# Start-up of the attention phase: timing of the first group's row maxima, its row DMAs shared between two queues, a shorter first lead of score units, and the order of cuts and sums in the early groups

A Trainium2 kernel in raw Bass, reviewed for correctness before it was run.

## The reference

~~~python
import numpy as np
import jax
import jax.numpy as jnp
def _softmax(x, axis=-1):
    return jax.nn.softmax(x, axis=axis)
def _gelu(x):
    return jax.nn.gelu(x, approximate=True)
def _silu(x):
    return jax.nn.silu(x)
def _sigmoid(x):
    return jax.nn.sigmoid(x)
def _layernorm(x, axis=-1, eps=1e-05):
    m = jnp.mean(x, axis=axis, keepdims=True)
    v = jnp.var(x, axis=axis, keepdims=True)
    return (x - m) / jnp.sqrt(v + eps)
def _scatter_add(tgt, idx, src, axis=0):
    return tgt.at[idx].add(src)
def _segment_sum(src, seg, n):
    return jax.ops.segment_sum(src, seg, n)
kernel_name = 'mk_macaron_d1_jaxref_r8_e3f896'
def setup_inputs(seed: int=0):
    np.random.seed(seed)
    _w = jnp.asarray
    def _L0_attn_setup():
        import jax, jax.numpy as jnp
        import numpy as np
        B, S, HID = (2, 256, 128)
        NH = 16
        HD = HID // NH
        BASE = 10000.0
        def rotate_half(x):
            x1, x2 = jnp.split(x, 2, axis=-1)
            return jnp.concatenate((-x2, x1), axis=-1)
        key = jax.random.key(seed)
        ks = jax.random.split(key, 9)
        sc = 1.0 / np.sqrt(HID)
        inp = {'x': jax.random.normal(ks[0], (B, S, HID), dtype=jnp.float32), 'wq': jax.random.normal(ks[1], (HID, HID), dtype=jnp.float32) * sc, 'bq': jnp.zeros((HID,), dtype=jnp.float32), 'wk': jax.random.normal(ks[2], (HID, HID), dtype=jnp.float32) * sc, 'bk': jnp.zeros((HID,), dtype=jnp.float32), 'wv': jax.random.normal(ks[3], (HID, HID), dtype=jnp.float32) * sc, 'bv': jnp.zeros((HID,), dtype=jnp.float32), 'wo': jax.random.normal(ks[4], (HID, HID), dtype=jnp.float32) * sc, 'bo': jnp.zeros((HID,), dtype=jnp.float32)}
        return inp
    _L0_attn_in = _L0_attn_setup()
    def _L0_ffn_setup():
        import jax, jax.numpy as jnp
        import numpy as np
        EPS = 1e-06
        LN_EPS = 1e-05
        def _absmean_core(W):
            gamma = jnp.mean(jnp.abs(W)) + EPS
            Ws = W / gamma
            Wq = jnp.sign(Ws) * jnp.minimum(jnp.round(jnp.abs(Ws)), 1.0)
            return (Wq, gamma)
        @jax.custom_vjp
        def absmean(W):
            return _absmean_core(W)[0]
        def _absmean_fwd(W):
            Wq, gamma = _absmean_core(W)
            return (Wq, gamma)
        def _absmean_bwd(gamma, g):
            return (g / gamma,)
        absmean.defvjp(_absmean_fwd, _absmean_bwd)
        def layernorm(x, w, b, eps=LN_EPS):
            mu = jnp.mean(x, axis=-1, keepdims=True)
            var = jnp.mean((x - mu) ** 2, axis=-1, keepdims=True)
            return (x - mu) * jax.lax.rsqrt(var + eps) * w + b
        key = jax.random.key(seed)
        k1, k2, k3 = jax.random.split(key, 3)
        d, h = (128, 512)
        B, T = (8, 256)
        return {'x': jax.random.normal(k1, (B, T, d), jnp.float32), 'W_fc': jax.random.normal(k2, (h, d), jnp.float32), 'ln_w': jnp.ones((h,), jnp.float32), 'ln_b': jnp.zeros((h,), jnp.float32), 'W_proj': jax.random.normal(k3, (d, h), jnp.float32)}
    _L0_ffn_in = _L0_ffn_setup()
    _d = {'L0_attn_x': _L0_attn_in['x'], 'L0_attn_wq': _L0_attn_in['wq'], 'L0_attn_bq': _L0_attn_in['bq'], 'L0_attn_wk': _L0_attn_in['wk'], 'L0_attn_bk': _L0_attn_in['bk'], 'L0_attn_wv': _L0_attn_in['wv'], 'L0_attn_bv': _L0_attn_in['bv'], 'L0_attn_wo': _L0_attn_in['wo'], 'L0_attn_bo': _L0_attn_in['bo'], 'L0_ffn_W_fc': _L0_ffn_in['W_fc'], 'L0_ffn_ln_w': _L0_ffn_in['ln_w'], 'L0_ffn_ln_b': _L0_ffn_in['ln_b'], 'L0_ffn_W_proj': _L0_ffn_in['W_proj']}
    _x0 = _d['L0_attn_x']
    _d['L0_attn_x'] = jax.random.normal(jax.random.fold_in(jax.random.key(seed), 1), (1, 2048, 128), dtype=_x0.dtype)
    del _x0
    return _d
def reference(L0_attn_x, L0_attn_wq, L0_attn_bq, L0_attn_wk, L0_attn_bk, L0_attn_wv, L0_attn_bv, L0_attn_wo, L0_attn_bo, L0_ffn_W_fc, L0_ffn_ln_w, L0_ffn_ln_b, L0_ffn_W_proj):
    def _L0_attn_ref(x, wq, bq, wk, bk, wv, bv, wo, bo):
        import jax, jax.numpy as jnp
        import numpy as np
        B, S, HID = (2, 256, 128)
        NH = 16
        HD = HID // NH
        BASE = 10000.0
        def rotate_half(x):
            x1, x2 = jnp.split(x, 2, axis=-1)
            return jnp.concatenate((-x2, x1), axis=-1)
        b, s, _ = x.shape
        def proj(w, bias):
            return (x @ w.T + bias).reshape(b, s, NH, HD).transpose(0, 2, 1, 3)
        q = proj(wq, bq)
        k = proj(wk, bk)
        v = proj(wv, bv)
        inv_freq = 1.0 / BASE ** (jnp.arange(0, HD, 2, dtype=jnp.float32) / HD)
        t = jnp.arange(s, dtype=jnp.float32)
        freqs = jnp.einsum('i,j->ij', t, inv_freq)
        emb = jnp.concatenate((freqs, freqs), axis=-1)
        cos = jnp.cos(emb)[None, None]
        sin = jnp.sin(emb)[None, None]
        q = q * cos + rotate_half(q) * sin
        k = k * cos + rotate_half(k) * sin
        scores = jnp.einsum('bhqd,bhkd->bhqk', q, k) / np.sqrt(HD).astype(np.float32)
        attn = jax.nn.softmax(scores, axis=-1)
        out = jnp.einsum('bhqk,bhkd->bhqd', attn, v)
        out = out.transpose(0, 2, 1, 3).reshape(b, s, HID)
        return out @ wo.T + bo
    def _L0_ffn_ref(x, W_fc, ln_w, ln_b, W_proj):
        import jax, jax.numpy as jnp
        import numpy as np
        EPS = 1e-06
        LN_EPS = 1e-05
        def _absmean_core(W):
            gamma = jnp.mean(jnp.abs(W)) + EPS
            Ws = W / gamma
            Wq = jnp.sign(Ws) * jnp.minimum(jnp.round(jnp.abs(Ws)), 1.0)
            return (Wq, gamma)
        @jax.custom_vjp
        def absmean(W):
            return _absmean_core(W)[0]
        def _absmean_fwd(W):
            Wq, gamma = _absmean_core(W)
            return (Wq, gamma)
        def _absmean_bwd(gamma, g):
            return (g / gamma,)
        absmean.defvjp(_absmean_fwd, _absmean_bwd)
        def layernorm(x, w, b, eps=LN_EPS):
            mu = jnp.mean(x, axis=-1, keepdims=True)
            var = jnp.mean((x - mu) ** 2, axis=-1, keepdims=True)
            return (x - mu) * jax.lax.rsqrt(var + eps) * w + b
        h = jnp.einsum('btd,hd->bth', x, absmean(W_fc))
        h = jax.nn.gelu(h, approximate=False)
        h = layernorm(h, ln_w, ln_b)
        return jnp.einsum('bth,dh->btd', h, absmean(W_proj))
    x = L0_attn_x
    x = x + 0.5 * _L0_ffn_ref(_layernorm(x, axis=-1), L0_ffn_W_fc, L0_ffn_ln_w, L0_ffn_ln_b, L0_ffn_W_proj)
    x = x + _L0_attn_ref(_layernorm(x, axis=-1), L0_attn_wq, L0_attn_bq, L0_attn_wk, L0_attn_bk, L0_attn_wv, L0_attn_bv, L0_attn_wo, L0_attn_bo)
    x = x + 0.5 * _L0_ffn_ref(_layernorm(x, axis=-1), L0_ffn_W_fc, L0_ffn_ln_w, L0_ffn_ln_b, L0_ffn_W_proj)
    return x
_drawn_inputs = setup_inputs
def setup_inputs(seed=0):
    import zlib
    import numpy as np
    out = dict(_drawn_inputs(seed))
    spreads = {'L0_attn_bq': (0.0, 0.8),
     'L0_attn_bk': (0.0, 0.8),
     'L0_attn_bv': (0.0, 0.8),
     'L0_attn_bo': (0.0, 0.8),
     'L0_ffn_ln_w': (1.0, 0.2),
     'L0_ffn_ln_b': (0.0, 0.1)}
    factors = {'L0_attn_wq': 8.0, 'L0_attn_wk': 8.0, 'L0_attn_wv': 3.562, 'L0_attn_wo': 3.195}
    for name, (base, spread) in spreads.items():
        noise = np.random.default_rng([zlib.crc32(name.encode()), seed]).standard_normal(out[name].shape)
        drawn = base * np.exp(spread * noise) if base else spread * noise
        out[name] = jnp.asarray(drawn.astype(out[name].dtype))
    for name, factor in factors.items():
        out[name] = (out[name] * factor).astype(out[name].dtype)
    return out
~~~

## The kernel before

This version passed the check below.

Parts that the change does not touch are left out, as marked.

~~~python
from contextlib import ExitStack
import numpy as np
import concourse.bass as bass
from concourse import mybir
F32 = mybir.dt.float32
BF16 = mybir.dt.bfloat16
ALU = mybir.AluOpType
ACT = mybir.ActivationFunctionType
AX = mybir.AxisListType
P = 128
S = 2048
D = 128
H = 512
NH = 16
HD = D // NH
NT = S // P
CT = 4
NC = NT // CT
CS = CT * P
KH = H // P
LN_EPS = 1e-5
ABS_EPS = 1e-6
Q_PART = (0, 1, 0, 1, 2, 0)
K_PART = (0, 1, 1, 0, 0, 2)
HR = 64
R_QK = len(Q_PART) * HD
R_ALL = R_QK + 3
PAIRS = NH // 2
SCALE = float(1.0 / np.sqrt(np.float32(HD)))
VW = 2 * HD
VCOLS = NH * VW + 32 - VW
A_STEP = CT * NC
B_STEP = 2 * NT
QH = CS // 2
PV_LAG = 2
LEAD_FIRST = 31
LEAD = 25
LEAD_STEP = 64
CUTS_FIRST = 11
FILL_FROM = 8
FILL_MORE = 14
PRING = 16
NG = NC * PAIRS
UNITS = NG * A_STEP
TOP_AT = 1
CUT_AT = 3
REC_AT = 6
OUT_AT = 2
ROW_DMAS = 4
OD_DMAS = 4
TURNS = ((0, 0), (1, 0), (0, 1), (1, 1), (0, 2), (0, 3), (1, 2), (1, 3))
ORDER = [(g, q, kb) for g, kb in TURNS for q in range(CT)]
ORDER += [(g, u % CT, u // CT) for g in range(2, NG) for u in range(A_STEP)]
LAST_OF = [max(n for n, (of, _, _) in enumerate(ORDER) if of == g) for g in range(NG)]
WIDE_FROM = (2 * (UNITS - LEAD) + 3) // 4 * 4
WIDE = 5
WIDE_OUT_AT = 6
LATE = {(NG - 2, 19): ("O", 0), (NG - 2, 23): ("O", 1), (NG - 2, 31): ("O", 2),
        (NG - 1, 11): ("F", 0), (NG - 1, 15): ("F", 1), (NG - 1, 23): ("F", 2), (NG - 1, 27): ("H", 0)}
WARM = 7
W_DMAS = 9
QK_SEQ = ("K0", "Q0", "K1", "K2", "K3")
UNIT_SEQ = (("K0", 0), ("K0", 1), ("Q0", 0), ("Q0", 1), ("K1", 0), ("K1", 1), ("K2", 0), ("Q1", 0),
            ("K2", 1), ("Q1", 1), ("K3", 0), ("K3", 1), ("Q2", 0), ("Q2", 1), ("Q3", 0), ("Q3", 1))
UNIT_BANK = (3, 2, 3, 2, 2, 3, 7, 4, 5, 6, 4, 6, 7, 4, 6, 7)
XT_BANK = (2, 3, 2, 3, 2, 3, 6, 7)
V_BANK = (4, 5, 5, 5)
PLACE_SEQ = (("K0", 0), ("Q0", 0), ("K0", 1), ("Q0", 1), ("K1", 0), ("K1", 1), ("K2", 0), ("K2", 1), ("K3", 0), ("K3", 1))
PLACE_BANK = (4, 6, 4, 6, 4, 6, 4, 6, 4, 6)
PARTS = 3
Q_STEPS = 3
Q_DMAS = len(Q_PART)
C_EXP = 3
C_ONE = 1
C_RING = PRING // 2
def rope_tables():
    inv = (1.0 / 10000.0 ** (np.arange(0, HD, 2, dtype=np.float32) / np.float32(HD))).astype(np.float32)
    ang = (np.arange(S, dtype=np.float32)[:, None] * inv[None, :]).astype(np.float32).astype(np.float64)
    cos = np.concatenate([np.cos(ang), np.cos(ang)], 1)
    sin = np.concatenate([-np.sin(ang), np.sin(ang)], 1)
    both = np.stack([cos, sin], 0).astype(np.float32)
    both = np.broadcast_to(both.reshape(2, S, 1, HD), (2, S, NH, HD)).reshape(2, S, P)
    return np.ascontiguousarray(both.transpose(2, 0, 1))
def macaron(nc, x, wq, bq, wk, bk, wv, bv, wo, bo, w_fc, ln_w, ln_b, w_proj, out):
    rope_dram = nc.inline_tensor(rope_tables(), name="rope_tables").ap()
    q_dram = nc.dram_tensor("q_bounce", [NC - 1, P, 3, CS], BF16, kind="Internal").ap()
    k_dram = nc.dram_tensor("part_bounce", [len(QK_SEQ), P // 2, 3, CS], BF16, kind="Internal").ap()
    ones_dram = nc.inline_tensor(np.full((3, PAIRS // 2, S // 2), 0x3F803F80, np.uint32).view(np.float32), name="ones_rows").ap()
    recip_dram = nc.dram_tensor("recip_bounce", [NC - 1, P, CS // HD], F32, kind="Internal").ap()
    with ExitStack() as ctx:
        def sb(name, shape, dt=F32):
            return ctx.enter_context(nc.sbuf_tensor(name, shape, dt))
        def sem(name):
            return ctx.enter_context(nc.semaphore(name))
        ps = ctx.enter_context(nc.psum_tensor("ps", [P, 8, 512], F32))
        psb = ps[:, :, :].bitcast(BF16)
        FC, TP = 0, 7
        PR = (4, 6)
        TB, MB, WB = 4, 5, 6
        A0, EXP, PO = 0, (4, 5, 7), 6
        X = sb("X", [P, NT, D])
        X1 = sb("X1", [P, NT, D])
        X2 = sb("X2", [P, NT, D])
        Y = X1
        XB = sb("XB", [P, NT, D])
        ring = sb("ring", [P, PRING, CS])
        hid = (ring[:, 0:KH, :], ring[:, 3 * KH:4 * KH, :])
        sq = ring[:, KH:2 * KH, :]
        sqsum = ring[:, 2 * KH:2 * KH + 2, :]
        XT = ring[:, 2 * KH + 2:2 * KH + 4, :]
        xn = sb("xn", [P, 2, CT, D])
        st = sb("st", [P, NT, 6])
        mv = sb("mv", [P, NT, 2])
        ve = sb("ve", [P, NT])
# ... lines 115 to 143 left out
        WT = sb("WT", [P, 2, D])
        WQK = sb("WQK", [P, 2, 2, D])
# ... lines 146 to 159 left out
        KT = sb("KT", [P, PAIRS, S], BF16)
        QT = sb("QT", [P, PAIRS, S], BF16)
        XF = QT[:, 0:2, :].rearrange("p j n -> p (j n)").bitcast(F32)
        OT = X[:, :, :].rearrange("p t d -> p (t d)")
        OD = rope[:, :, 0:2 * CS].rearrange("p k (c n) -> p c k n", c=2)
# ... lines 165 to 172 left out
        mp = sb("mp", [P, 2, 32], BF16)
        mrow = sb("mrow", [P, 2, 32], BF16)
        outT = sb("outT", [P, 2, QH])
        dense = sb("dense", [P, 2, CS // HD])
# ... lines 177 to 238 left out
        q_in = [[sem(f"q_in{h}_{c}") for c in range(1, NC)] for h in range(2)]
        m_in = [[sem(f"m_in{h}_{j}") for j in range(PAIRS)] for h in range(2)]
        a_ready = sem("a_ready")
        a_free = sem("a_free")
# ... lines 243 to 248 left out
        mp_ready = sem("mp_ready")
        rows_ready = sem("rows_ready")
        o_out = [[sem(f"o_out{h}_{x}") for x in range(2)] for h in range(2)]
        od_rec = sem("od_rec")
        rec_out = sem("rec_out")
        rec_in = sem("rec_in")
        ot_ready = sem("ot_ready")
        turned = sem("turned")
        taken = sem("taken")
        o_ready = sem("o_ready")
        y_ready = sem("y_ready")
        y_out = sem("y_out")
        y_half = sem("y_half")
        block = ctx.enter_context(nc.Block())
        def row_slots(h, j, c, a):
            to = QT[HR * h + R_QK:HR * h + R_ALL, j, c * CS:(c + 1) * CS]
            return to.rearrange("r (q a n) -> r q a n", q=CT, a=4)[:, :, a, :]
        def sum_rows(h, kind, half, g):
            j, c = g % PAIRS, g // PAIRS
            r, to = 64 * h + 32 * half + HD * kind, 64 * h + HD * j
            if kind and c < NC - 1:
                n = HD // 2
                return (dense[to + n * half:to + n * (half + 1), c % 2, :],
                        outT[r:r + 1, g % 2, :].rearrange("r (x n) -> r x n", x=n))
            return (OD[to:to + HD, c % 2, kind, half * QH:(half + 1) * QH], outT[r:r + HD, g % 2, :])
        def q_slots(h, c, r):
            at = q_dram[c - 1].rearrange("(j h d) s n -> h d j s n", h=2, d=HD)
            return QT[HR * h + HD * r:HR * h + HD * (r + 1), :, c * CS:(c + 1) * CS], at[h][:, :, Q_PART[r], :]
        def half_slots(h, s, r):
            n, c = "QK".index(QK_SEQ[s][0]), int(QK_SEQ[s][1])
            at = k_dram[s].rearrange("(j h d) s n -> h d j s n", h=2, d=HD)
            return ((QT, KT)[n][HR * h + HD * r:HR * h + HD * (r + 1), PAIRS // 2:PAIRS, c * CS:(c + 1) * CS],
                    at[h][:, :, (Q_PART, K_PART)[n][r], :])
        def unit_bank(x, k):
            return UNIT_BANK[UNIT_SEQ.index((x, k))]
        def unit_emptied(x, k):
            before = UNIT_SEQ[:UNIT_SEQ.index((x, k)) + 1]
            if x in QK_SEQ:
                return unit_turned, sum(y in QK_SEQ for y, _ in before)
            return unit_kept, sum(y not in QK_SEQ for y, _ in before)
        def place_emptied(x, par):
            return place_ev, PLACE_SEQ.index((x, par)) + 1
        def place_bank(x, par):
            return PLACE_BANK[PLACE_SEQ.index((x, par))]
        def fc_bank(n, k):
            return FC + ((n * KH + k) % 2 if n < NC else k)
        def hid_of(n):
            return hid[n % 2 if n < NC else 0]
        def late_tiles(bank):
            return ps[:, bank, :].rearrange("p (t d) -> p t d", t=CT)
        def o_tiles(c):
            return late_tiles(A0 + c % 2 if c < NC - 1 else TP)
        def f_tiles(c):
            return late_tiles((A0 + 1, A0, A0 + 1, PR[0])[c])
        def exp_bank(n):
            if n < WIDE_FROM:
                return EXP[n % C_EXP]
            i = (n - WIDE_FROM) % WIDE
            return EXP[(WIDE_FROM + i) % C_EXP] if i < C_EXP else A0 + i - 1
        def chunk(t, c):
            return t[:, bass.ds(c * CT, CT), :]
        @block.sync
        def _(sp):
            tokens = x.rearrange("a (t p) d -> p (a t) d", p=P)
            sp.dma_start(wfc_n[:, :, :], w_fc.rearrange("(k p) d -> p k d", p=P)).then_inc(wf_in, 16)
            sp.dma_start(X[:, 0:CT, :], tokens[:, 0:CT, :]).then_inc(x0_in, 16)
            sp.dma_start(wpj_n[:, :], w_proj).then_inc(wp_in, 16)
            sp.dma_start(X[:, CT:NT, :], tokens[:, CT:NT, :]).then_inc(x_in, 16)
            sp.wait_ge(x_in, 16)
            sp.wait_ge(w_in, 16 * W_DMAS)
            for n in range(2):
                sp.dma_start(rope[:, n, :], rope_dram[:, n, :]).then_inc(rope_in, 16)
            for h in range(2):
                sp.dma_start(KT[HR * h + R_QK:HR * h + R_ALL, PAIRS // 2:PAIRS, :].bitcast(F32), ones_dram).then_inc(k_ones_in, 16)
            def rows(g):
                j, c = g % PAIRS, g // PAIRS
                sp.wait_ge(rows_ready, g + 1)
                for a in range(4):
                    sp.dma_start(row_slots(0, j, c, a), mrow[32 * a:32 * a + 3 * CT, g % 2, :])\
                        .then_inc(m_in[0][j], 16)
            def sums(g):
                sp.wait_ge(po_free, g + C_ONE + 1)
                if g >= 2 * PAIRS and g % PAIRS == 0:
                    sp.wait_ge(ot_ready, g // PAIRS - 1)
                for kind in range(2):
                    for half in range(2):
                        to, at = sum_rows(0, kind, half, g)
                        sp.dma_start(to, at).then_inc(o_out[0][g % 2], 16)
            def spread(c):
                sp.wait_ge(od_rec, c + 1)
                sp.dma_start(recip_dram[c], dense[:, c % 2, :]).then_inc(rec_out, 16)
                sp.wait_ge(rec_out, 16 * (c + 1))
                whole = recip_dram[c].rearrange("(g s) n -> g (s n)", s=HD)
                sp.dma_start(OD[:, c % 2, 1, :], whole.unsqueeze(1).broadcast_to([NH, HD, CS])).then_inc(rec_in, 16)
            def q_bounce(c):
                sp.wait_ge(q_step, 7 * c)
                sp.dma_start(q_dram[c - 1], q_cut[:, :, :]).then_inc(q_out, 16)
            def q_scatter(c, first):
                sp.wait_ge(q_out, 16 * c)
                for r in range(first, first + Q_DMAS // 2):
                    to, at = q_slots(0, c, r)
                    sp.dma_start(to, at).then_inc(q_in[0][c - 1], 16)
            def half_bounce(s):
                sp.wait_ge(cut2, s + 1)
                sp.dma_start(k_dram[s], parts[s % PARTS][P // 2:P, :, :]).then_inc(half_out[s], 16)
            def half_scatter(s):
                sp.wait_ge(half_out[s], 16)
                for r in range(Q_DMAS):
                    to, at = half_slots(0, s, r)
                    sp.dma_start(to, at).then_inc(half_in[0][s], 16)
            half_bounce(0)
            half_bounce(1)
            half_scatter(0)
            half_scatter(1)
            for s in range(2, len(QK_SEQ)):
                half_bounce(s)
                half_scatter(s)
            rows(0)
            for g in range(NG):
                if g < CUTS_FIRST:
                    rows(g + 1)
                if g:
                    sums(g - 1)
                if CUTS_FIRST <= g < NG - 1:
                    rows(g + 1)
                if g > PAIRS and g % PAIRS == 3:
                    spread(g // PAIRS - 1)
                c = g // Q_STEPS
                if 1 <= c < NC:
                    if g % Q_STEPS == 0:
                        q_bounce(c)
                    else:
                        q_scatter(c, Q_DMAS // 2 * (g % Q_STEPS - 1))
            sums(NG - 1)
            y_rows = out.rearrange("a (t p) d -> p (a t) d", p=P)
            for c in range(NC - 1):
                sp.wait_ge(y_ready, c + 1)
                sp.dma_start(y_rows[:, c * CT:(c + 1) * CT, :], chunk(Y, c)).then_inc(y_out, 16)
            sp.wait_ge(y_half, 1)
            sp.dma_start(y_rows[:, NT - CT:NT - CT // 2, :], Y[:, NT - CT:NT - CT // 2, :]).then_inc(y_out, 16)
            sp.wait_ge(y_out, 16 * (NC + 1))
        @block.gpsimd
        def _(pool):
            g = nc.gpsimd
            for free, credit in ((p_ready, C_EXP), (pv_done, C_RING), (po_free, C_ONE)):
                pool.sem_inc(free, credit)
            g.memset(ident[:, :], 0.0)
            g.memset(identb[:, :], 0.0)
            g.memset(place[:, :, :, :, :], 0.0)
            g.memset(mp[:, :, :], 0.0).then_inc(ident0, 1)
            pool.wait_ge(ident0, 1)
            g.affine_select(out=ident[:, :], in_=ident[:, :], compare_op=ALU.not_equal, fill=1.0, base=0,
                            pattern=[[-1, P]], channel_multiplier=1).then_inc(made, 1)
# ... lines 402 to 461 left out
            def q_piece(c, piece):
# ... lines 463 to 469 left out
                elif piece == 1:
# ... lines 471 to 474 left out
                    g.tensor_tensor(a, a, b, ALU.add).then_inc(q_step, 1)
                else:
                    pool.wait_ge(q_step, done + 4)
                    g.tensor_tensor(q_cut[:, 1, :], a, q_cut[:, 0, :], ALU.subtract).then_inc(q_step, 1)
# ... lines 479 to 486 left out
            MSTEPS = 4
            def cut_max(i):
# ... lines 489 to 499 left out
                if i >= 2:
                    pool.wait_ge(rows_ready, i - 1)
                step(g.tensor_tensor(parts[:, :, 0, :], zero, whole, ALU.subtract))
                step(g.tensor_tensor(left, whole, parts[:, :, 0, :], ALU.add))
# ... lines 504 to 507 left out
            def rows(i):
                j, c = i % PAIRS, i // PAIRS
                pool.wait_ge(rows_ready, i + 1)
                for a in range(4):
                    g.dma_start(row_slots(1, j, c, a), mrow[32 * a + 3 * CT:32 * a + 6 * CT, i % 2, :])\
                        .then_inc(m_in[1][j], 16)
            def sums(i):
                pool.wait_ge(po_free, i + C_ONE + 1)
# ... lines 516 to 538 left out
            for i in range(NG):
                if i == NG - 1:
                    for c in range(NC - 1):
                        ln_scale(2, c, c)
                if i < CUTS_FIRST:
                    cut_max(i + 1)
                    rows(i + 1)
                if i:
                    sums(i - 1)
                if CUTS_FIRST <= i < NG - 1:
                    cut_max(i + 1)
                    rows(i + 1)
# ... lines 551 to 569 left out
        def _(dve):
# ... lines 571 to 580 left out
            def norm_rows(which, src, c, b):
# ... lines 582 to 585 left out
                for i in range(CT):
                    last = v.tensor_scalar(xl[:, c // 2, c % 2, i, :] if which == 2 else xn[:, n % 2, i, :], rows_of(src, c, i),
                                           mv[:, b * CT + i, 0:1], rs[:, b * CT + i:b * CT + i + 1],
                                           ALU.subtract, ALU.mult)
# ... lines 590 to 636 left out
            def add_squares(n):
                for k in range(1, KH):
# ... lines 639 to 641 left out
                    if k > 1:
                        dve.drain()
                    last = v.tensor_tensor(sqsum[:, n % 2, :], sqsum[:, n % 2, :] if k > 1 else sq[:, 0, :], sq[:, k, :],
                                           ALU.add)
                last.then_inc(sq_ready, 1)
# ... lines 647 to 709 left out
            norm1(0)
            update(1)
            stats1(1)
            dve.wait_ge(rope_in, 32)
            dve.wait_ge(xb_ready, NC)
            turned_half("K0", 0)
            turned_half("K0", 1)
            add_squares(2)
            norm1(1)
            turned_sum("K0")
            variance(2)
            turned_half("Q0", 0)
            rest("K0")
            update(2)
            turned_half("Q0", 1)
            stats1(2)
            turned_sum("Q0")
            add_squares(3)
            rest("Q0")
            last_part("K0")
            variance(3)
            turned_half("K1", 0)
            turned_half("K1", 1)
            update(3)
            turned_sum("K1")
            last_part("Q0")
            stats1(3)
            norm1(2)
            rest("K1")
            norm1(3)
            def row_max(n):
                g, q, kb = ORDER[n]
                bank = A0 + 2 * (n % 2)
                dve.wait_ge(a_ready, n + 1)
                v.tensor_reduce(mh[:, g % 2, :, q, kb], ps[:, bank:bank + 2, :], AX.X, ALU.max)\
                    .then_inc(a_free, 1)
            def whole_max(i):
                dve.wait_ge(a_free, LAST_OF[i] + 1)
                if i:
                    dve.wait_ge(mp_ready, i)
                v.tensor_reduce(top[:, :], mh[:, i % 2, :, :, :].rearrange("p h q n -> p (h q) n"), AX.X, ALU.max)\
                    .then_inc(top_ready, 1)
            def max_rows(i):
                dve.wait_ge(mp_ready, i + 1)
                if i >= 2:
                    for h in range(2):
                        dve.wait_ge(m_in[h][(i - 2) % PAIRS], 16 * ROW_DMAS * ((i - 2) // PAIRS + 1))
                v.transpose(mrow[:, i % 2, :], mp[:, i % 2, :]).then_inc(rows_ready, 1)
            def reciprocals(c):
                for h in range(2):
                    for x in range(2):
                        dve.wait_ge(o_out[h][x], 16 * OD_DMAS * (c + 1) * PAIRS // 2)
                sums = dense[:, c % 2, :] if c < NC - 1 else OD[:, c % 2, 1, :]
                v.reciprocal(sums, sums).then_inc(od_rec, 1)
            for n in range(UNITS):
                row_max(n)
                if n == 0:
                    last_part("K1")
                    turned_half("K2", 0)
                if n == 2:
                    turned_half("K2", 1)
                if n == 3:
                    turned_sum("K2")
                if n == 6:
                    rest("K2")
                    turned_half("K3", 0)
                if n == 8:
                    turned_half("K3", 1)
                if n == 9:
                    turned_sum("K3")
                    last_part("K2")
                if n == 12:
                    rest("K3")
                if n == 15:
                    last_part("K3")
                if n - TOP_AT in LAST_OF:
                    whole_max(LAST_OF.index(n - TOP_AT))
                if n - CUT_AT in LAST_OF:
                    max_rows(LAST_OF.index(n - CUT_AT))
                g, u = n // A_STEP, n % A_STEP
                if g > PAIRS and g % PAIRS == 3 and u == REC_AT:
                    reciprocals(g // PAIRS - 1)
            whole_max(NG - 1)
            max_rows(NG - 1)
            def take(c):
                dve.wait_ge(turned, c + 1)
                v.tensor_copy(XF[:, c * CS:(c + 1) * CS].rearrange("p (t d) -> p t d", t=CT), f_tiles(c)).then_inc(taken, 1)
            def output_chunk(c):
                dve.wait_ge(o_ready, c + 1)
                v.tensor_tensor(chunk(X2, c), o_tiles(c), chunk(X2, c), ALU.add).then_inc(x2_ready, 1)
                dve.wait_ge(x2_ready, c + 1)
                row_stats(X2, c, c)
            dve.wait_ge(x2_bias, NC)
            for c in range(NC - 1):
                output_chunk(c)
            dve.wait_ge(b_ready, (NG - 4) * B_STEP)
            for c in range(NC - 1):
                norm_rows(2, X2, c, c)
                if c:
                    take(c - 1)
            take(NC - 2)
            reciprocals(NC - 1)
            dve.wait_ge(od_rec, NC)
            v.tensor_tensor(OT[:, (NC - 1) * CS:NC * CS], OD[:, (NC - 1) % 2, 0, :], OD[:, (NC - 1) % 2, 1, :],
                            ALU.mult).then_inc(ot_ready, 1)
            add_squares(NC)
            output_chunk(NC - 1)
            variance(NC)
            norm_rows(2, X2, NC - 1, NC - 1)
            update(NC)
            add_squares(NC + 1)
            take(NC - 1)
            variance(NC + 1)
            update(NC + 1)
            add_squares(NC + 2)
            variance(NC + 2)
            add_squares(NC + 3)
            update(NC + 2)
            variance(NC + 3)
            update(NC + 3)
        @block.scalar
        def _(act):
            a = nc.scalar
            act.dma_start(lnw[:, :], ln_w.rearrange("(k p) -> p k", p=P), allow_slow_non_contiguous=True)\
                .then_inc(fold_w_in, 16)
            act.dma_start(lnb[:, :], ln_b.rearrange("(k p) -> p k", p=P), allow_slow_non_contiguous=True)\
                .then_inc(w_in, 16)
            for n, w in enumerate((wq, wk, wv, wo)):
                act.dma_start(w_n[:, n, :], w).then_inc(w_in, 16)
            for n, b in enumerate((bq, bk, bv, bo)):
                act.dma_start(biasB[:, n, :], b.partition_broadcast(P)).then_inc(w_in, 16)
            act.wait_ge(consts, 1)
            a.activation(table[:, 0:1], half_neg[:, 0:1], ACT.Gelu)
            act.wait_ge(consts, 2)
            chosen = stacked[:, :].rearrange("p (a h d) -> p a h d", a=2, h=2)
            for n in range(2):
                for r in range(len(Q_PART)):
                    to = place[:, n, (Q_PART, K_PART)[n][r], :, :].rearrange("p a (h n) -> p a h n", h=2)
                    a.copy(to[:, :, :, HD * r:HD * (r + 1)], chosen)
            half = HD // 2
            def set_up():
                act.wait_ge(w_in, 16 * W_DMAS)
                for k in range(KH):
                    a.activation(lnbB[:, k, :], ones[:, :], ACT.Copy, scale=lnb[:, k:k + 1])
                for n in range(2):
                    at, to = (t[:, n, :].rearrange("p (h d) -> p h d", d=HD) for t in (biasB, biasR))
                    a.copy(to[:, :, 0:half], at[:, :, half:HD])
                    a.copy(to[:, :, half:HD], at[:, :, 0:half])
                a.copy(wo_n[:, :].rearrange("p (h j d) -> p h j d", h=2, j=PAIRS),
                       w_n[:, 3, :].rearrange("p (j h d) -> p h j d", j=PAIRS, h=2)).then_inc(act_setup, 1)
            def take_xt(n):
                act.wait_ge(xt_done, n + 1)
                if n < NC:
                    a.copy(XF[:, n * CS:(n + 1) * CS], ps[:, XT_BANK[n], :]).then_inc(xt_ready, 1)
                else:
                    if n >= NC + 2:
                        c = n - NC - 2
# ... lines 867 to 869 left out
            def gelu(n, k):
                act.wait_ge(fc_ready, n * KH + k + 1)
                back = 2 if n < NC else 1
                if n >= back:
                    if k == 0:
# ... lines 875 to 917 left out
            def put(x, par):
                c, bank = int(x[1]), place_bank(x, par)
                act.wait_ge(placed, PLACE_SEQ.index((x, par)) + 1)
                at = ps[:, bank:bank + 2, :]
                if x[0] == "K":
                    a.activation(KT[:, par:par + 3:2, c * CS:(c + 1) * CS], at, ACT.Identity, bias=k_ones[:, 3:4])\
                        .then_inc(place_ev, 1)
                else:
                    a.copy(QT[:, par:par + 3:2, c * CS:(c + 1) * CS], at).then_inc(place_ev, 1)
            def values(c):
                act.wait_ge(v_ready, c + 1)
                act.wait_ge(v_set, 1)
                a.copy(Vx[:, c * CT:(c + 1) * CT, 0:NH * VW].rearrange("p t (h n) -> p t h n", n=VW)[:, :, :, 0:HD],
                       ps[:, V_BANK[c], :].rearrange("p (t h n) -> p t h n", t=CT, n=HD)).then_inc(v_free, 1)
            gelus(0)
            take_xt(1)
            square(0, 0)
            square(0, 1)
            gelu(1, 0)
            square(0, 2)
            square(0, 3)
            gelu(1, 1)
            copy_weights()
            take_xt(2)
            gelu(1, 2)
            gelu(1, 3)
            squares(1)
            gelu(2, 0)
            take_xt(3)
            square(2, 0)
            gelu(2, 1)
            gelu(2, 2)
            square(2, 1)
            take_xt(4)
            gelu(2, 3)
            square(2, 2)
            square(2, 3)
            gelu(3, 0)
            first_cut("K0")
            gelu(3, 1)
            square(3, 0)
            square(3, 1)
            gelu(3, 2)
            gelu(3, 3)
            square(3, 2)
            square(3, 3)
            first_cut("Q0")
            take_xt(5)
            second_cut("K0")
            second_cut("Q0")
            values(0)
            values(1)
            first_cut("K1")
            put("K0", 0)
            put("Q0", 0)
            take_xt(6)
            second_cut("K1")
            put("K0", 1)
            put("Q0", 1)
            keep(1, 0)
            keep(1, 1)
            take_xt(7)
            first_cut("K2")
            put("K1", 0)
            put("K1", 1)
            second_cut("K2")
            values(2)
            keep(2, 0)
            keep(2, 1)
            values(3)
            first_cut("K3")
            keep(3, 0)
            second_cut("K3")
            put("K2", 0)
            keep(3, 1)
            put("K2", 1)
            put("K3", 0)
            put("K3", 1)
            def exp_tile(g, k):
                n = g * B_STEP + k
                act.wait_ge(b_ready, n + 1)
                if k % 2 == 0:
                    act.wait_ge(pv_done, n // 2 + 1)
                a.activation(ring[:, n % PRING, :], ps[:, exp_bank(n), :], ACT.Exp, scale=SCALE).then_inc(p_ready, 1)
            def take_out(g):
                act.wait_ge(pv_done, (g + 1) * NT + C_RING)
                if g >= 2:
                    for h in range(2):
                        act.wait_ge(o_out[h][g % 2], 16 * OD_DMAS * (g // 2))
                a.copy(outT[:, g % 2, :], ps[:, PO, 0:QH]).then_inc(po_free, 1)
            for g in range(NG):
                for k in range(B_STEP):
                    exp_tile(g, k)
                    if g and k == (OUT_AT if g * B_STEP < WIDE_FROM else WIDE_OUT_AT):
                        take_out(g - 1)
            take_out(NG - 1)
            for n in range(NC, 2 * NC):
                gelus(n)
                squares(n)
            act.wait_ge(y_ready, NC)
            act.dma_start(out.rearrange("a (t p) d -> p (a t) d", p=P)[:, NT - CT // 2:NT, :], Y[:, NT - CT // 2:NT, :])\
                .then_inc(y_out, 16)
        @block.tensor
        def _(pe):
            t = nc.tensor
            def put_xt(n, *emptied):
                pe.wait_ge(xn_ready, n + 1)
                for event, count in emptied:
                    pe.wait_ge(event, count)
                for i in range(CT):
                    last = t.transpose(ps[:, XT_BANK[n], i * P:(i + 1) * P], xn[:, n % 2, i, :], ident[:, :])
                last.then_inc(xt_done, 1)
            def expand_block(n, k):
                c = n % NC
                if n >= NC:
                    pe.wait_ge(h_ready, (n - 1) * KH + k + 1)
                elif n * KH + k >= 2:
                    pe.wait_ge(h_ready, n * KH + k - 1)
                if n < NC and k == 0:
                    pe.wait_ge(xt_ready, n + 1)
                t.matmul(ps[:, fc_bank(n, k), :], WfcT[:, k * P:(k + 1) * P], XF[:, c * CS:(c + 1) * CS],
                         start=True, stop=True).then_inc(fc_ready, 1)
            def expand(n):
                for k in range(KH):
                    expand_block(n, k)
            def warm(n, bank):
                for _ in range(n):
                    t.matmul(ps[:, bank, 0:H], identb[:, :], warm_in[:, :], start=True, stop=True)
            def sum_abs(n):
                pe.wait_ge(abs_sum, n + 1)
                t.matmul(ps[:, MB, n:n + 1], ones[:, :], asum[:, n:n + 1], start=True, stop=True).then_inc(abs_all, 1)
            def turn_ternary(n):
                pe.wait_ge(tern_ready, n + 1)
                for k in range(KH):
                    last = t.transpose(psb[:, TB, n * H + k * P:n * H + (k + 1) * P], tern[:, n, k * P:(k + 1) * P],
                                       identb[:, :])
                last.then_inc(tern_turned, 1)
            def other_weights():
                pe.wait_ge(act_setup, 1)
                pe.wait_ge(fold_in, 2)
                for k in range(KH):
                    t.matmul(ps[:, MB, P:2 * P], lnbB[:, k, :], WpT[:, k, :], start=(k == 0), stop=(k == KH - 1))
                for k in range(KH):
                    t.matmul(ps[:, MB, 2 * P:3 * P], ones[:, :], WpS[:, k, :], start=(k == 0), stop=(k == KH - 1))
                for n in range(2):
                    for k in range(2):
                        at = 3 * P + 32 * (2 * n + k)
                        last = t.transpose(ps[:, MB, at:at + 32], (biasB, biasR)[k][0:32, n, :], ident[0:32, 0:32])
                last.then_inc(folded, 1)
                for n in range(4):
                    last = t.transpose(ps[:, WB, n * P:(n + 1) * P], w_n[:, n, :] if n < 3 else wo_n[:, :], ident[:, :])
                last.then_inc(w_turned, 1)
            def out_tile(i, parity):
                bank = PR[parity] + i // 2
# ... lines 1072 to 1119 left out
            def max_mm(m):
# ... lines 1121 to 1125 left out
                if x == 0:
                    if n >= 2:
                        pe.wait_ge(a_free, n - 1)
                    elif n == 0:
                        pe.wait_ge(h_ready, NC * KH)
                    else:
                        pe.wait_ge(*unit_emptied("K1", 1))
                    if g < 2 and q == 0:
                        pe.wait_ge(place_ev, max(PLACE_SEQ.index((y, g)) for y in ("Q0", f"K{kb}")) + 1)
                    if g == PAIRS // 2 and q == 0:
                        for y in ("Q0", f"K{kb}") if kb == 0 else (f"K{kb}",):
                            for part in range(2):
                                pe.wait_ge(half_in[part][QK_SEQ.index(y)], 16 * Q_DMAS)
                    if c and j == 0 and q == 0 and kb == 0:
                        for part in range(2):
                            pe.wait_ge(q_in[part][c - 1], 16 * Q_DMAS)
                at = c * CS + q * P
                mm = t.matmul(ps[:, A0 + 2 * (n % 2) + h, :], QT[rows, j, at:at + P],
# ... lines 1144 to 1146 left out
            def exp_mm(g, k):
# ... lines 1148 to 1150 left out
                if k == 0:
                    for x in range(2):
                        pe.wait_ge(m_in[x][j], (c + 1) * 16 * ROW_DMAS)
                    if g == PAIRS // 2:
                        pe.wait_ge(k_ones_in, 32)
# ... lines 1156 to 1178 left out
            def late(kind, c):
# ... lines 1180 to 1189 left out
                elif kind == "H":
                    pe.wait_ge(taken, 2)
                    expand_block(NC, 0)
                else:
                    pe.wait_ge(xn_ready, c + 2 * NC + 1)
                    if c == NC - 1:
# ... lines 1196 to 1199 left out
            def maximum(n):
                if FILL_FROM <= n < LEAD_FIRST:
                    if n >= 2:
                        pe.wait_ge(a_free, n - 1)
                    warm(1 if n < FILL_MORE else 2, A0 + 2 * (n % 2))
                max_mm(2 * n)
                max_mm(2 * n + 1)
# ... lines 1207 to 1301 left out
            place_first("K3", 1, place_emptied("K2", 1))
            for n in range(23, LEAD_FIRST):
                maximum(n)
            lead = LEAD_FIRST
            for g in range(NG):
                for k in range(B_STEP):
# ... lines 1308 to 1347 left out
_INS = ['L0_attn_x', 'L0_attn_wq', 'L0_attn_bq', 'L0_attn_wk', 'L0_attn_bk', 'L0_attn_wv', 'L0_attn_bv',
        'L0_attn_wo', 'L0_attn_bo', 'L0_ffn_W_fc', 'L0_ffn_ln_w', 'L0_ffn_ln_b', 'L0_ffn_W_proj']
_OUTS = [((1, S, D), 'float32')]
def kernel(**inputs):
# ... lines 1352 to 1357 left out
    for name in _INS:
        a = _np.ascontiguousarray(inputs[name])
        arrays[f"in_{name}_dram"] = a
        args.append(nc.dram_tensor(f"in_{name}_dram", a.shape, _mybir.dt.from_np(a.dtype), kind="ExternalInput").ap())
    for i, (shape, dtype) in enumerate(_OUTS):
        dt = _mybir.dt.from_np(_np.dtype(dtype))
        args.append(nc.dram_tensor(f"out_{i}_dram", shape, dt, kind="ExternalOutput").ap())
# ... lines 1365 to 1368 left out
~~~

## The change

The change shortens the path from the score-maximum units to the first exponential. The first group's overall maximum and its transposed rows are taken one unit earlier on the vector engine. Two of its four row DMAs for the lower half move to the scalar engine's queue, so that the two queues issue them in parallel. The tensor engine runs 29 units ahead instead of 31 before the first exponential, and from group 2 on the output sums go out before the next group's cut.

~~~diff
--- before.py
+++ after.py
@@ -32,12 +32,12 @@
 A_STEP = CT * NC
 B_STEP = 2 * NT
 QH = CS // 2
 PV_LAG = 2
-LEAD_FIRST = 31
+LEAD_FIRST = 29
 LEAD = 25
 LEAD_STEP = 64
-CUTS_FIRST = 11
+CUTS_FIRST = 2
 FILL_FROM = 8
 FILL_MORE = 14
 PRING = 16
 NG = NC * PAIRS
@@ -322,9 +322,9 @@
                 sp.dma_start(KT[HR * h + R_QK:HR * h + R_ALL, PAIRS // 2:PAIRS, :].bitcast(F32), ones_dram).then_inc(k_ones_in, 16)
             def rows(g):
                 j, c = g % PAIRS, g // PAIRS
                 sp.wait_ge(rows_ready, g + 1)
-                for a in range(4):
+                for a in range(2 if g == 0 else 4):
                     sp.dma_start(row_slots(0, j, c, a), mrow[32 * a:32 * a + 3 * CT, g % 2, :])\
                         .then_inc(m_in[0][j], 16)
             def sums(g):
                 sp.wait_ge(po_free, g + C_ONE + 1)
@@ -781,11 +781,15 @@
                 if n == 12:
                     rest("K3")
                 if n == 15:
                     last_part("K3")
-                if n - TOP_AT in LAST_OF:
+                if n == LAST_OF[0]:
+                    whole_max(0)
+                if n == LAST_OF[0] + CUT_AT - TOP_AT:
+                    max_rows(0)
+                if n - TOP_AT in LAST_OF[1:]:
                     whole_max(LAST_OF.index(n - TOP_AT))
-                if n - CUT_AT in LAST_OF:
+                if n - CUT_AT in LAST_OF[1:]:
                     max_rows(LAST_OF.index(n - CUT_AT))
                 g, u = n // A_STEP, n % A_STEP
                 if g > PAIRS and g % PAIRS == 3 and u == REC_AT:
                     reciprocals(g // PAIRS - 1)
@@ -992,8 +996,11 @@
             keep(3, 1)
             put("K2", 1)
             put("K3", 0)
             put("K3", 1)
+            act.wait_ge(rows_ready, 1)
+            for part in range(2, 4):
+                act.dma_start(row_slots(0, 0, 0, part), mrow[32 * part:32 * part + 3 * CT, 0, :]).then_inc(m_in[0][0], 16)
             def exp_tile(g, k):
                 n = g * B_STEP + k
                 act.wait_ge(b_ready, n + 1)
                 if k % 2 == 0:
~~~

## The check

The check is the build for the chip, then a run in the instruction-level simulator with its race detector on. The run must end, and the outputs must be finite and agree with the reference within bounds. The ways it can end:

A. it passes
B. a data race: two accesses to the same memory (SBUF, PSUM or DRAM) that nothing orders, a PSUM bank conflict among them
C. a semaphore race: a wait that different increments can meet, or an increment or clear that is not ordered with a wait and can change what the wait sees
D. deadlock or hang: instructions wait on each other for ever, whether the build finds the cycle, the simulator stops, or the run times out
E. NaN or inf turns up in an output or on the way
F. wrong values: finite, but they differ from the reference by more than the check allows
G. a read of memory that was never written or still holds another tile's data, or an access out of bounds
H. the build refuses the kernel: no space, an operand or instruction that the hardware rules do not allow, or a check of the builder such as low-precision accumulation
I. the chip stops the program with an error

## The review, before the run

**Constants.** `TURNS` puts group 0's last units at 20..23 and group 1's at 28..31, so `LAST_OF[0]` is 23 and `LAST_OF[1]` is 31. `NG` is 32 and `UNITS` is 512.

**Vector loop.**
- `whole_max(0)` now runs at n=23 and `max_rows(0)` at n=25.
- `whole_max(0)` waits `a_free >= 24`. `row_max(23)`, issued just before it, supplies the 24th increment, so all of `mh[:, 0]` is complete.
- `LAST_OF[1:]` keeps n=24 and n=26 from repeating group 0. `LAST_OF.index` still returns the right group, because the values are unique.
- Each group gets exactly one `top_ready` and one `rows_ready`.

**Split row DMAs.**
- `m_in[0][0]` gets 2×16 from SP and 2×16 from ACT, which makes the 64 that `exp_mm` waits for. Slots 0,1 and 2,3 cover all four.
- `g == 0` limits the short loop to the first group, so `rows(8)` still adds 64 for the 128 threshold.
- `rows(8)` cannot mix with the first four. `max_rows(2)` waits `m_in[h][0] >= 64` and precedes `rows_ready` 9.
- Two queues already share `y_out`, so this pattern is not new here.

**Memory touched by the ACT DMAs.**
- Source `mrow[..., 0, :]`: `act.wait_ge(rows_ready, 1)` orders the read after the transpose. `max_rows(2)` waits for the full 64 before overwriting.
- Destination QT rows 48..50 of pair 0: `put("Q0", 0)` also writes these partitions. `rows_ready` follows `row_max`, which follows `max_mm`, which waits on `place_ev`. That orders the DMA after the put's completion, not merely after its issue.

**Can ACT's new wait deadlock?** ACT blocks before any exponential. `rows_ready` 1 needs `row_max(25)`, Pool's first cut and the PE's unit 25. The PE issues units 23..28 before its main loop. Everything these need from ACT, up to `put("K3", 1)`, stands before the wait. No cycle.

**`LEAD_FIRST = 29`.**
- Unit 28 is (g=1, kb=3, q=0), the unit that waits `place_ev` for `("K3", 1)`, count 10. It is still inside `range(23, 29)`.
- The PE therefore knows that banks 4..7 are drained before the first `exp_mm` reuses them. A lead of 28 would have lost this wait.
- Dropping units 29 and 30 loses only `a_free` counts 28 and 29, which guard nothing else before the exponentials.
- `exp_mm(1, 0)` needs `rows(1)`, hence unit 34. About 45 units are out by step 32.
- The lead still ends at `LEAD`, so `WIDE_FROM` and `LATE` should keep their meaning. The lead loop itself is not shown.

**`CUTS_FIRST = 2`: the place that deserves the least trust.**
- For i=2..10, SP and Pool now run `sums(i-1)` before `rows(i+1)`. The vector engine stops after `row_max(16i+34)` until Pool's `cut_max(i+1)`, which now waits for `take_out(i-1)`.
- With that stop, `a_free` reaches 16i+35, so the PE can issue units up to 16i+36.
- `take_out(i-1)` needs the previous group's last PV, issued at k=3 of group i. With a lead of at most 29, the PE has asked for roughly unit 16i+32 by then. There is slack, so no deadlock.
- `reciprocals(0)` at unit 182 waits for `sums(7)`, which is available in exponential group 8, near unit 160.
- The chunk-1 queries must land before unit 128, around exponential group 6. `q_scatter` in iteration 5 needs only `sums(4)` and unit 114.

**Race exposure of earlier sums.** `OD` lies over rope chunks 0 and 1. `sums(0)` keeps its place after `rows(2)`. For chunk 1, SP has already waited `q_step` 7 in `q_bounce(1)`. `outT` reuse is still guarded by `o_out` and `po_free`.

**Numerics and legality.** The maxima are the same values. The DMA shapes are those SP used before, and ACT already issues DMAs.

Chances: A 88%, B 4%, C 2%, D 4%, E 0.5%, F 1%, G 0.3%, H 0.1%, I 0.1%.

Forecast: A

## The result

The version passed the check.

## An earlier try

An earlier version of this change failed with a data race:

~~~text
RaceCondition: Single-core race (core 0)
WRITE(QT) without proper synchronization with prior op WRITE(QT) that updates m_in1_0 to 48, but this WRITE only waited on m_in1_0 >= 0. Both are SDMA packets (numbered per (queue, engine) ring, over the whole run, in the order their producers registered them): prior is packets on SWDGE queue 0 (qPoolDynamic) engines 6,7,8 (#32 on engine 0); current is packets on HWDGE queue of Activation (qActDynamicHW) engines 0,1,2 (#11 on engine 0): different DMA queues, and nothing but a waited semaphore orders packets across queues. Remedy: wait the earlier DMA's semaphore before issuing the later one.
Prior Instruction I-615 :  PL DMACopy out=[dt.bfloat16@QT_set+1835072:[[16384, 3], [128, 4], [1, 32]]] in=[dt.bfloat16@mrow_set+4864:[[64, 12], [1, 1], [1, 32]]] queue=qPoolDynamic mode=Copy oob_is_err=True cce_op=AluOpType.bypass single_packet=False ant_dge_precooked=False  update:S[m_in1_0]+=16
[cut]
~~~

From that version to this one:

~~~diff
--- before.py
+++ after.py
@@ -992,21 +992,20 @@
             first_cut("K3")
             keep(3, 0)
             second_cut("K3")
             put("K2", 0)
             keep(3, 1)
             put("K2", 1)
             put("K3", 0)
             put("K3", 1)
             act.wait_ge(rows_ready, 1)
-            for a4 in range(2, 4):
-                for h in range(2):
-                    act.dma_start(row_slots(h, 0, 0, a4), mrow[32 * a4 + 3 * CT * h:32 * a4 + 3 * CT * (h + 1), 0, :])                        .then_inc(m_in[h][0], 16)
+            for part in range(2, 4):
+                act.dma_start(row_slots(0, 0, 0, part), mrow[32 * part:32 * part + 3 * CT, 0, :]).then_inc(m_in[0][0], 16)
             def exp_tile(g, k):
                 n = g * B_STEP + k
                 act.wait_ge(b_ready, n + 1)
                 if k % 2 == 0:
                     act.wait_ge(pv_done, n // 2 + 1)
                 a.activation(ring[:, n % PRING, :], ps[:, exp_bank(n), :], ACT.Exp, scale=SCALE).then_inc(p_ready, 1)
             def take_out(g):
                 act.wait_ge(pv_done, (g + 1) * NT + C_RING)
                 if g >= 2:
~~~

## Which parts matter

Each of these was run through the same check:

- the change without its part at lines 36 to 39 (from `LEAD_FIRST = 31`) of the kernel before: passed the check
- the change without its part at lines 326 to 326 (from `for a in range(4):`) of the kernel before: failed with a data race ("RaceCondition: Single-core race (core 0) / WRITE(QT) without proper synchronization with prior op WRITE(QT) that updates m_in0_0 to 32, but this WRITE only waited on m_in0_0 >= 0. Both are SDMA packets (numbered per (queue, engine) ring, over the whole run, in the order their producers registered them): prior is packets on HWDGE queue of Activation (qActDynamicHW) engines 0,1,2 (#10 on engine 0); current is packets on HWDGE queue of SP (qSPDynamicHW) engines 0,1,2 (#45 on engine 0): different DMA queues, and nothing but a waited semaphore orders packets ")
- the change without its part at lines 996 to 996 (from `def exp_tile(g, k):`) of the kernel before: deadlocked ("DeadlockException: Deadlock detected! / simulate(): machine quiescent with 14 timeline(s) still parked — deadlock: /   core 0 I-111: parked on SemWait { wait: SyncWait { sync_type: semaphore, id: 205, ant_name: Some("rows_ready"), wait_mode: sem_ge_imm, wait_value: Some(2), wait_reg: None }, receive_overhead_ns: 0 }")

## Why

**Split of the first group's row DMAs.** This is the risky part, and the runs bear on it directly. SP's `rows(0)` now issues parts 0 and 1 through `range(2 if g == 0 else 4)`. ACT issues parts 2 and 3 through `row_slots(0, 0, 0, part)`. The `a` index of `row_slots` picks disjoint columns, so each slot of the lower half has one writer.

Pool's loop `for a in range(4)` over `row_slots(1, ...)` is unchanged and keeps the upper half to itself. The sums are 2×16 + 2×16 = 64 on `m_in[0][0]` and 4×16 = 64 on `m_in[1][0]`. These are what `(c + 1) * 16 * ROW_DMAS` asks for at c = 0.

Three shown failures mark the edges of this.
- The earlier try let ACT also write h = 1. Pool still wrote those slots, and the detector reported two unordered writes to QT on `m_in1_0`.
- With SP's `range(4)` kept beside ACT's DMAs, the same race appears on `m_in0_0`, between the ACT and SP queues.
- Without ACT's DMAs the run deadlocks. `m_in[0][0]` can then reach only 32, so `exp_mm(0, 0)` cannot pass its wait for 64. In the PE's code that product comes after `range(23, LEAD_FIRST)`, whose last unit is 28. The printed waiter wants `rows_ready` 2, which comes from `max_rows(1)` at n = 34, behind `row_max(34)`. Unit 34 therefore lies behind the PE's stop. The PE loop body is left out and the other 13 parked timelines are not printed, so this chain is an inference that fits the text.

**Memory around the ACT DMAs.** `act.wait_ge(rows_ready, 1)` orders the read of `mrow` after the transpose. `max_rows(2)` waits for 64 on `m_in[h][0]` before writing that slot again, and this covers ACT's two transfers. `rows_ready` 1 follows `a_free >= 24`, so every group 0 unit has been reduced. Those units had waited for `place_ev`, so the copy of `put("Q0", 0)` into QT is complete as well.

**ACT's wait.** It stands after `put("K3", 1)` and before any exponential. `rows_ready` 1 needs units up to 25, which the PE issues before its main loop. A wait placed before the puts of K2 would block ACT ahead of `place_ev` counts that unit 24 needs (not run).

**Earlier maximum.** `row_max(n)` is the first line of the vector loop. `whole_max(0)` at n = 23 therefore waits for an increment already issued, and `a_free >= LAST_OF[0] + 1` covers the same-engine read of `mh`. The Trainium skill's VectorE page says that program order alone does not make such a read safe. `LAST_OF[1:]` keeps group 0 from running twice. A second pass would add an extra `top_ready` (not run).

**Constants.** With `LEAD_FIRST` 31 and `CUTS_FIRST` 11 restored the version also passes, so the rest of the change does not need the pair of new values to be correct. At 29 the PE still issues unit 28, which waits for `place_ev` 10. A lead of 28 was not run.

**Not settled.** No run restores the earlier maximum alone, or changes `LEAD_FIRST` and `CUTS_FIRST` separately. No time is shown, so whether the change is faster is open.

## On a chip

The pass shows that the simulator's schedule is ordered and its values agree; no run on a chip is shown. The wait for the full 64 across two queues rests on the Trainium skill's DMA page, which says that only the full count means the data has landed. The same page says that issuing from several engines saves only issue time, so the size of any gain is open.

## The review in hindsight

The forecast was right. The deciding steps were the count "2×16 from SP and 2×16 from ACT, which makes the 64" together with "Slots 0,1 and 2,3 cover all four", and the placing of ACT's wait after `put("K3", 1)`. The runs with SP's or ACT's part left out fail as the count and the slot cover predict: slots written from two queues in one, a count that stops at 32 in the other.

There is one gap. The review did not say that Pool's `row_slots(1, ...)` loop still issues all four parts and that ACT must therefore keep to h = 0. The earlier try broke exactly there. The review also gave its least trust to `CUTS_FIRST`, while the version passes with the new constants and all three shown failures lie in the row split.

## What to carry to other kernels

When some DMAs move to another queue, list every writer of every slot and add up every semaphore, for all the queues involved. A slot left with two writers that no wait orders is a race even when both write the same bytes, and a DMA that nobody issues leaves a wait for the full sum short, as in the run that parked here. Trim the old issuer for exactly the trips and halves that the new issuer takes. Wait for the full sum of the transfers that the wait is to cover, and check that every later transfer on the semaphore is issued behind a wait for that sum, as `rows(8)` is behind the wait for 64 in `max_rows(2)`.
